# A change to a kernel

A Trainium2 kernel in raw Bass. Each change is traced through the code before it is run; then its result is given, and at the end why.

## The inputs

From the reference program:

~~~python
kernel_name = 'mk_conv_attn_hybrid_d2_conv_nhwc384_0b9d5f'
~~~

The reference program's inputs, by name, type and shape:

~~~text
x: float32 [8, 32, 32, 384]
L0_conv_qkv_w: float32 [384, 1152]
L0_conv_qkv_b: float32 [1152]
L0_conv_proj_w: float32 [384, 384]
L0_conv_proj_b: float32 [384]
L0_conv_rel_pos_h: float32 [63, 64]
L0_conv_rel_pos_w: float32 [63, 64]
L1_attn_Wq: float32 [384, 384]
L1_attn_Wk: float32 [384, 384]
L1_attn_Wv: float32 [384, 384]
L1_attn_Wo: float32 [384, 384]
L1_attn_bo: float32 [384]
L1_ffn_c_fc_1: float32 [1536, 32]
L1_ffn_c_fc_2: float32 [1, 12]
L1_ffn_c_proj_1: float32 [32, 1536]
L1_ffn_c_proj_2: float32 [12, 1]
~~~

## The kernel

This version passes the check below. Parts that the changes do not touch are left out, as marked.

~~~python
from contextlib import ExitStack
import concourse.bass as bass
from concourse import mybir
F32 = mybir.dt.float32
F16 = mybir.dt.float16
BF16 = mybir.dt.bfloat16
ALU = mybir.AluOpType
ACT = mybir.ActivationFunctionType
AX = mybir.AxisListType
P = 128
IMG = 32
T = IMG * IMG
NT = T // P
C = 384
NC_ = C // P
# ... lines 16 to 18 left out
BANK = 512
# ... lines 20 to 22 left out
NF = FF // P
FA, FB = 32, 12
# ... lines 25 to 50 left out
def allocate(nc, ctx, m):
    def sb(name, shape, dt):
        return ctx.enter_context(nc.sbuf_tensor(name, shape, dt))
# ... lines 54 to 64 left out
    m.c1 = sb("c1", [3 * FA, FF], F16)
    m.cp = sb("cp", [P, NF, FA], F32)
    m.cf2 = sb("cf2", [P, FB], F32)
    m.f2sum = sb("f2sum", [P, 1], F32)
    m.cp2 = sb("cp2", [P, FB], F32)
    m.spread = sb("spread", [P, FA], F32)
# ... lines 71 to 77 left out
    m.x = sb("x", [P, NT, C], F32)
    m.hT = sb("hT", [P, NC_, T], F16)
    m.lT = sb("lT", [P, NC_, T], F16)
    m.o = sb("o", [P, NT, C], F32)
    m.qa = sb("qa", [P, NH, T], F16)
    m.qb = sb("qb", [P, NH, T], F16)
    m.qc = sb("qc", [P, NH, T], F16)
    m.ka0 = sb("ka0", [P, NH, T], F16)
    m.kc = sb("kc", [P, NH, T], F16)
    m.v = sb("v", [P, NT, NH, VW], F16)
    m.p32 = sb("p32", [P, RING, 2, BANK], F32)
    m.ph = sb("ph", [P, RING, 2, BANK], F16)
    m.pl = sb("pl", [P, RING, 2, BANK], F16)
    m.stats = sb("stats", [P, NT, 6], F32)
    m.mv = sb("mv", [P, NT, 2], F32)
    m.gstats = sb("gstats", [P, 2, 6], F32)
    m.gmv = sb("gmv", [P, NC_, 2], F32)
    m.small = sb("small", [P, 6, NT], F32)
    m.ln = sb("ln", [P, 3, NT], F32)
    m.rowt = sb("rowt", [NT, P], F16)
# ... lines 98 to 103 stand in the diff
    def __init__(self, nc, ctx, m, d, norm, qkv, stored):
        self.nc, self.m, self.d, self.norm, self.qkv, self.stored = nc, m, d, norm, qkv, stored
        held = m.p32[:, :, :, :].rearrange("p a b c -> p (a b c)")[:, 0:9 * C].rearrange("p (n a b) -> p n a b", n=3, a=3)
        self.stage = [held[:, 0], held[:, 1], held[:, 2], m.x[:, 0:3, :], m.x[:, 3:6, :]]
        self.pieces = []
        w0 = d.qkv_w.rearrange("(k p) n -> p k n", p=P)
        for k in range(NC_):
            self.pieces.append((w0[:, k, :].rearrange("p (a b) -> p a b", a=3), m.wqkv_hi[0][:, k, :].rearrange("p (a b) -> p a b", a=3),
                                m.wqkv_lo[0][:, k, :].rearrange("p (a b) -> p a b", a=3)))
        for i, w in enumerate((d.wq, d.wk, d.wv)):
            self.pieces.append((w.rearrange("(k p) n -> p k n", p=P), m.wqkv_hi[1][:, :, i * C:(i + 1) * C], m.wqkv_lo[1][:, :, i * C:(i + 1) * C]))
        for n, w in enumerate((d.proj_w, d.wo)):
            self.pieces.append((w.rearrange("(k p) n -> p k n", p=P), m.wo_hi[n][:, :, :], m.wo_lo[n][:, :, :]))
        self.rel2 = m.ph[:, 0, :, :].rearrange("p a b -> p (a b)").bitcast(F32)[0:NREL, 0:4 * HD].rearrange("p (a b) -> p a b", a=4)
        self.anti = m.ph[:, 1, :, :].rearrange("p a b -> p (a b)").bitcast(F32)[0:NREL, 0:NREL]
        self.c1in = m.pl[:, 0, :, :].rearrange("p a b -> p (a b)").bitcast(F32)[:, 0:NF * FA].rearrange("p (a b) -> p a b", a=NF)
        self.cpin = m.o[0:FA, 0:4, :].rearrange("p a b -> p (a b)")
        self.relf = m.pl[:, 1, :, :].rearrange("p a b -> p (a b)").bitcast(F32)[:, 0:2 * NREL].rearrange("p (a b) -> p a b", a=2)
        self.loads = [ctx.enter_context(nc.semaphore(f"const_load{i}")) for i in range(self.NS)]
        names = ("ffn_in", "first_in", "rel_in", "biases_in", "hi_done", "lo_done", "ident_made", "group_made", "anti_made", "bv_made", "ka_made", "made",
# ... lines 124 to 139 left out
    def weight_high(self, act, i):
        _, hi, _ = self.pieces[i]
        act.wait_ge(self.loads[i % self.NS], 16 * (i // self.NS + 1))
        self.nc.scalar.activation(hi, self.stage[i % self.NS], ACT.Copy).then_inc(self.s["hi_done"], 1)
    def weight_low(self, dve, i):
        _, hi, lo = self.pieces[i]
        dve.wait_ge(self.s["hi_done"], i + 1)
        self.nc.vector.tensor_tensor(lo, self.stage[i % self.NS], hi, ALU.subtract).then_inc(self.s["lo_done"], 1)
    def scalar(self, act):
        nc, m, d, s, norm, qkv = self.nc, self.m, self.d, self.s, self.norm, self.qkv
# ... lines 150 to 157 left out
        nc.scalar.activation(m.cp[:, :, :], m.ps[:, 7, 0:NF * FA].rearrange("p (a b) -> p a b", a=NF), ACT.Copy).then_inc(s["cp_out"], 1)
# ... lines 159 to 163 left out
        for r in range(2):
            nc.scalar.activation(m.c1[r * FA:(r + 1) * FA, :], m.ps[0:FA, 1:4, :].rearrange("p a b -> p (a b)"), ACT.Copy).then_inc(s["c1_hi"], 1)
        act.wait_ge(s["biases_in"], 16 * 6)
        for i in range(2 * NPAIR):
            for parity in range(2):
                qkv.pair_high(act, i, (parity,))
# ... lines 170 to 176 left out
    def vector(self, dve):
        nc, m, s, norm, qkv = self.nc, self.m, self.s, self.norm, self.qkv
# ... lines 179 to 214 left out
        nc.vector.tensor_tensor(m.c1[2 * FA:3 * FA, :], m.ps[0:FA, 1:4, :].rearrange("p a b -> p (a b)"), m.c1[0:FA, :], ALU.subtract).then_inc(s["c1_lo"], 1)
# ... lines 216 to 230 left out
        nc.vector.reduce_sum(m.f2sum[:, :], m.cf2[:, :], AX.X).then_inc(s["const_dve"], 1)
        for i in range(4, len(self.pieces)):
            self.weight_low(dve, i)
    def gpsimd(self, pool):
        nc, m, s, norm, qkv = self.nc, self.m, self.s, self.norm, self.qkv
# ... lines 236 to 268 left out
        for n in range(0, 2 * NC_, 2):
            norm.low(pool, n)
# ... lines 271 to 276 left out
        for j in range(4):
            carve(m.spread[j * FA:(j + 1) * FA, :], ALU.not_equal, 1.0, 0, [[-1, FA]], 1, "filled" if j < 3 else "made")
        for i in range(NPAIR):
            pool.wait_ge(qkv.s["lo"], qkv.s.at("lo", 2 * i + 2))
# ... lines 281 to 284 left out
    def tensor(self, pe):
        nc, m, s, norm, qkv = self.nc, self.m, self.s, self.norm, self.qkv
# ... lines 287 to 291 left out
        for i in range(NF):
            nc.tensor.transpose(m.ps[:, 7, i * FA:(i + 1) * FA], self.cpin[:, i * P:(i + 1) * P], m.ident[0:FA, 0:FA]).then_inc(s["cp_mm"], 1)
# ... lines 294 to 302 left out
        for i in range(NF):
            nc.tensor.transpose(m.ps[0:FA, 1 + i // 4, (i % 4) * P:(i % 4 + 1) * P], self.c1in[:, i, :], m.ident[:, :]).then_inc(s["c1_mm"], 1)
        pe.wait_ge(s["lo_done"], NC_)
        for i in range(2 * NPAIR):
# ... lines 307 to 312 left out
            qkv.pair_products(pe, i, channel_ready=norm.ready if i == 0 else None)
# ... lines 314 to 328 left out
    def at(self, name, n):
        return self.image * self.each[name] + n
# ... lines 331 to 334 left out
class Norm:
    COUNTS = dict(transposed=6, copied=6, stats=6, agg=3, mean_mm=1, mean_out=1, dev=2, dev2=1, var_mm=1, var_eps=1, rstd=1, shift=1,
                  normed=6, hi=6, lo=6)
# ... lines 338 to 343 left out
        c, hf = n // 2, n % 2
        return self.m.xin[:, 4 * hf:4 * hf + 4, c * P:(c + 1) * P]
    def transposes(self, pe, n, bank):
        c, hf = n // 2, n % 2
        for t in range(4 * hf, 4 * hf + 4):
            mm = self.nc.tensor.transpose(self.m.ps[:, bank, (t % 4) * P:(t % 4 + 1) * P], self.m.xin[:, t, c * P:(c + 1) * P], self.m.ident[:, :])
        return mm
    def copy(self, act, n, bank):
        self.nc.scalar.activation(self.unit(n), tiles(self.m.ps[:, bank, :]), ACT.Copy).then_inc(self.s["copied"], 1)
    def stats(self, dve, n, bank):
        return self.nc.vector.bn_stats(self.m.gstats[:, n % 2, :], self.m.ps[:, bank, :])
# ... lines 355 to 357 left out
    def average(self, pe, bank, value):
        for i in range(NC_):
            near = [k for k in range(NC_) if abs(k - i) <= 1]
            for k in near:
                mm = self.nc.tensor.matmul(self.m.ps[:, bank, i:i + 1], self.m.group[:, k, i * P:(i + 1) * P], value(k),
                                           start=(k == near[0]), stop=(k == near[-1]))
        return mm
    def means(self, pe, bank):
        pe.wait_ge(self.s["agg"], self.s.at("agg", NC_))
        return self.average(pe, bank, lambda k: self.m.gmv[:, k, 0:1])
    def mean_out(self, dve, bank):
        return self.nc.vector.tensor_copy(self.mean_g, self.m.ps[:, bank, 0:NC_])
# ... lines 370 to 376 left out
    def variances(self, pe, bank):
        pe.wait_ge(self.s["dev2"], self.s.at("dev2", 1))
        return self.average(pe, bank, lambda k: self.tvar[:, k:k + 1])
    def eps(self, dve, bank):
        return self.nc.vector.tensor_scalar(self.veps, self.m.ps[:, bank, 0:NC_], 1e-5, None, ALU.add)
# ... lines 382 to 386 left out
    def normalise(self, act, n):
# ... lines 388 to 390 left out
        if n >= 2:
            act.wait_ge(s["lo"], s.at("lo", n - 1))
        self.nc.scalar.activation(tiles(self.held(n)), self.unit(n), ACT.Identity, scale=self.rstd[:, c:c + 1],
                                  bias=self.shift[:, c:c + 1]).then_inc(s["normed"], 1)
    def high(self, act, n):
        c, hf = n // 2, n % 2
        act.wait_ge(self.s["normed"], self.s.at("normed", n + 1))
        self.nc.scalar.activation(self.m.xin_hi(c, 4 * hf, 4 * hf + 4), tiles(self.held(n)), ACT.Copy).then_inc(self.s["hi"], 1)
    def low(self, pool, n):
        c, hf = n // 2, n % 2
        half = slice(4 * hf, 4 * hf + 4)
        pool.wait_ge(self.s["hi"], self.s.at("hi", n + 1))
        self.nc.gpsimd.tensor_tensor(self.m.xin_lo(c, 4 * hf, 4 * hf + 4), tiles(self.held(n)), self.m.xin_hi(c, 4 * hf, 4 * hf + 4),
                                     ALU.subtract).then_inc(self.s["lo"], 1)
class FirstNorm(Norm):
    COUNTS = dict(Norm.COUNTS, lo=3, lo_dve=3)
    def held(self, n):
        return (self.m.hT, self.m.lT)[n % 2][:, n // 2, :].bitcast(F32)
    def low_wait(self, eng, n):
        name = "lo" if n % 2 == 0 else "lo_dve"
# ... lines 411 to 413 left out
        self.nc.vector.tensor_scalar(tiles(self.held(n)), self.unit(n), self.rstd[:, c:c + 1], self.shift[:, c:c + 1],
                                     ALU.mult, ALU.add).then_inc(self.s["normed"], 1)
    def low(self, pool, n):
        self.subtract(pool, self.nc.gpsimd, n, "lo")
    def low_dve(self, dve, n):
        self.subtract(dve, self.nc.vector, n, "lo_dve")
    def subtract(self, eng, engine, n, name):
        c, hf = n // 2, n % 2
        half = slice(4 * hf, 4 * hf + 4)
        eng.wait_ge(self.s["hi"], self.s.at("hi", n + 1))
        engine.tensor_tensor(self.m.xin_lo(c, 4 * hf, 4 * hf + 4), tiles(self.held(n)), self.m.xin_hi(c, 4 * hf, 4 * hf + 4),
                             ALU.subtract).then_inc(self.s[name], 1)
    def ready(self, pe, c):
        for n in (2 * c, 2 * c + 1):
            self.low_wait(pe, n)
class Projections:
    COUNTS = (dict(mm=6, hi=12, lo=12, turned_hi=6, turned_lo=6, rel_mm=4, rel_hi=16, rel_lo=16, v_mm=8, v32=8, v_lo=8), dict(mm=6, hi=12, lo=12, v_mm=8, v32=8, v_lo=8))
    def __init__(self, nc, m, layer, s):
        self.nc, self.m, self.layer, self.s = nc, m, layer, s
# ... lines 433 to 440 stand in the diff
        return self.m.xin_lo(k, t0, t1) if self.layer == 0 else self.m.lT[:, k, t0 * P:t1 * P]
    def out2(self, i):
        return flat(self.m.ps[:, self.bank[i]:self.bank[i] + 2, :])
    def pair_products(self, pe, i, input_ready=None, part=(0, 2 * 3 * NC_), channel_ready=None):
        nc, m, s = self.nc, self.m, self.s
        if self.before[i] and part[0] == 0:
            pe.wait_ge(s["lo"], s.at("lo", self.before[i]))
        steps = [(w, x, k) for k in range(NC_) for w, x in ((self.wh, self.high), (self.wh, self.low), (self.wl, self.high))]
        if input_ready is None:
            order = [(n, j) for n in range(len(steps)) for j in range(2)]
        else:
            order = [(n, j) for j in range(2) for n in range(len(steps))]
        for n, j in order[part[0]:part[1]]:
            w, x, k = steps[n]
            if input_ready is not None and n % 3 == 0:
                input_ready(pe, j, k)
            if channel_ready is not None and n % 3 == 0 and j == 0:
                channel_ready(pe, k)
            mm = nc.tensor.matmul(m.ps[:, self.bank[i] + j, :], w[:, k, self.order[i] * P:(self.order[i] + 1) * P], x(k, 4 * j, 4 * j + 4),
                                  start=(n == 0), stop=(n == len(steps) - 1))
        if part[1] == len(order):
            mm.then_inc(s["mm"], 1)
    def fill(self, pe, begin, end):
        each = 2 * 3 * NC_
        for i in range(begin // each, (end - 1) // each + 1):
            self.pair_products(pe, i, part=(max(begin - i * each, 0), min(end - i * each, each)))
    def pair_high(self, act, i, heads=(0, 1)):
        nc, m, s = self.nc, self.m, self.s
        act.wait_ge(s["mm"], s.at("mm", i + 1))
        f = self.order[i]
        for e in heads:
            h = 2 * (f % NPAIR) + e
            dst = m.qa if f < NPAIR else self.ka
            if self.layer == 0:
                nc.scalar.activation(dst[own(h), slot(h), :], self.out2(i)[own(h), :], ACT.Identity, bias=m.bqk[own(h), f:f + 1]).then_inc(s["hi"], 1)
            else:
                nc.scalar.activation(dst[own(h), slot(h), :], self.out2(i)[own(h), :], ACT.Copy).then_inc(s["hi"], 1)
    def pair_low(self, dve, i, heads=(0, 1)):
        nc, m, s, layer = self.nc, self.m, self.s, self.layer
        f = self.order[i]
        for e in heads:
# ... lines 482 to 484 left out
            if layer == 0:
# ... lines 486 to 489 left out
            if layer == 0:
# ... lines 491 to 496 left out
            elif layer == 1:
                last = nc.vector.tensor_copy(self.ka[other(h), slot(h), :], src[own(h), slot(h), :])
            last.then_inc(s["lo"], 1)
    def turned(self, part, p, parity):
        src, dst = ((self.m.qa, self.m.hT), (self.m.qb, self.m.lT))[part]
# ... lines 502 to 504 left out
    def turn(self, pool, part, p, parity):
        dst, src = self.turned(part, p, parity)
        self.nc.gpsimd.tensor_scalar(dst, src, 1.0, 0.0, ALU.mult, ALU.add).then_inc(self.s[("turned_hi", "turned_lo")[part]], 1)
    def turn_all(self, pool):
        s = self.s
        for p in range(NPAIR):
            pool.wait_ge(s["lo"], s.at("lo", 2 * p + 2))
            for part in range(2):
                for parity in range(2):
                    self.turn(pool, part, p, parity)
# ... lines 515 to 533 left out
                    b = self.rel_base(parity, axis)
                    o = self.rel_out(n)[b:b + IMG, i, :].rearrange("p (s w) -> p s w", s=NPAIR)
                    x = q[rows, parity * NPAIR:(parity + 1) * NPAIR, :] if axis == 0 else turned[rows, :, :]
                    mm = nc.tensor.matmul(o, r[rows, axis, t0:t0 + IMG], x.rearrange("p s (a b) -> p s a b", a=IMG)[:, :, pos, :],
                                          start=(k == 0), stop=(k == 2), skip_group_check=True)
        mm.then_inc(s["rel_mm"], 1)
    def rel_views(self, r, buf):
        n, parity, axis = r // 4, r // 2 % 2, r % 2
        b = self.rel_base(parity, axis)
        src = self.rel_out(n)[b:b + IMG, :, :].rearrange("p i (s w) -> p i s w", s=NPAIR)
        full = buf[b:b + IMG, parity * NPAIR:(parity + 1) * NPAIR, :].rearrange("p s (h w) -> p s h w", h=IMG)
        if axis == 0:
            return src.rearrange("p i s w -> p s i w"), full[:, :, 8 * n:8 * n + 8, :]
        return src.rearrange("p i s h -> p s h i"), full[:, :, :, 8 * n:8 * n + 8]
    def rel_high(self, act, r):
        act.wait_ge(self.s["rel_mm"], self.s.at("rel_mm", r // 4 + 1))
        src, dst = self.rel_views(r, self.m.qa)
        self.nc.scalar.activation(dst, src, ACT.Copy).then_inc(self.s["rel_hi"], 1)
    def rel_low(self, dve, r):
        dve.wait_ge(self.s["rel_hi"], self.s.at("rel_hi", r + 1))
# ... lines 554 to 560 stand in the diff
        if t >= 2:
# ... lines 562 to 569 stand in the diff
    def v_high(self, act, t):
        nc, m, s = self.nc, self.m, self.s
        act.wait_ge(s["v_mm"], s.at("v_mm", t + 1))
        nc.scalar.activation(m.v[:, t, :, 0:HD], m.ps[:, 6 + t % 2, 0:C].rearrange("p (h d) -> p h d", d=HD), ACT.Copy)
        nc.scalar.activation(m.o[:, t, :], m.ps[:, 6 + t % 2, 0:C], ACT.Copy).then_inc(s["v32"], 1)
    def v_low(self, pool, t):
        pool.wait_ge(self.s["v32"], self.s.at("v32", t + 1))
        self.nc.gpsimd.tensor_tensor(self.m.v[:, t, :, HD + 1:VW], self.m.o[:, t, :].rearrange("p (h d) -> p h d", d=HD), self.m.v[:, t, :, 0:HD],
                                     ALU.subtract).then_inc(self.s["v_lo"], 1)
def flat_tile(ap):
    return ap if len(ap.shape) == 2 else ap.rearrange("p t q -> p (t q)")
class Attention:
    COUNTS = (dict(scores=48, exp=48, hi=48, pl_dve=24, pl_pool=48, pv=48, use=116, free=116, combined=6, row=96, recip=12,
                   out=12, ot_hi=6),
              dict(scores=36, exp=36, hi=36, pl_dve=18, pl_pool=36, pv=36, use=84, free=84, combined=6, row=96, recip=12,
                   out=12, ot_hi=6))
    def __init__(self, nc, m, layer, s, proj, norm=None, next_in=None):
        self.nc, self.m, self.layer, self.s, self.proj, self.norm_, self.next_in = nc, m, layer, s, proj, norm, next_in
        self.ka = m.ka0 if layer == 0 else m.qb
        self.causal = layer == 1
# ... lines 590 to 631 left out
        self.index = {}
        for u in self.prologue + [u for st in steps for u in st] + self.tail:
            self.index[u] = len(self.index)
        assert norm is None and not self.causal or self.COUNTS[layer]["use"] == len(self.index) and self.COUNTS[layer]["scores"] == self.N
        ahead = (4, 5, 0, 1, 2, 3) if self.causal else (4, 5, 2, 3)
        self.banks = [ahead[r % len(ahead)] if r < len(self.prologue) else 4 + r % 2 for r in range(len(self.index))]
        self.last_use = [max((q for q in range(r) if self.banks[q] == self.banks[r]), default=None) for r in range(len(self.index))]
        self.scores_after = [max((q for q, bank in enumerate(self.banks) if bank in (2 * i, 2 * i + 1)), default=None) for i in range(2)]
# ... lines 640 to 648 left out
        hf, _, q0 = self.groups[i % self.NG]
# ... lines 650 to 656 left out
    def bank(self, u):
        return self.banks[self.index[u]]
    def use(self, pe, u):
        nc, m, s, r = self.nc, self.m, self.s, self.index[u]
        if self.last_use[r] is not None:
            pe.wait_ge(s["free"], s.at("free", self.last_use[r] + 1))
        bank = self.bank(u)
        if u[0] == "max":
# ... lines 665 to 668 left out
            if diag:
                nc.tensor.matmul(m.ps[:, bank, w - P:w], m.identb[:, :], m.mask_qk[:, :], start=True, stop=False, skip_group_check=True)
            mm = nc.tensor.matmul(m.ps[:, bank, 0:w], m.qa[:, sl, qt * P:(qt + 1) * P], self.ka[:, sl, kh * BANK:kh * BANK + w],
                                  start=not diag, stop=True, skip_group_check=True)
        elif u[0] == "row":
            _, h = u
            pe.wait_ge(s["combined"], s.at("combined", h + 1))
            mm = nc.tensor.matmul(m.ps[0:NT, bank, 0:P], m.mxp[:, h % 2, 0, :], m.minus[:, :], start=True, stop=True, skip_group_check=True)
        elif u[0] == "unit":
            if u[1] == 0:
                pe.wait_ge(self.next_in, 16 * (self.norm_.s.image + 1))
            mm = self.norm_.transposes(pe, u[1], bank)
        elif u[0] == "mean":
            mm = self.norm_.means(pe, bank)
        elif u[0] == "variance":
            mm = self.norm_.variances(pe, bank)
        else:
            _, c, hf = u
            pe.wait_ge(s["out"], s.at("out", 4 * c + 3 + hf))
            for t in range(4 * hf, 4 * hf + 4):
                mm = nc.tensor.transpose(m.ps[:, bank, (t % 4) * P:(t % 4 + 1) * P], m.o[:, t, c * P:(c + 1) * P], m.ident[:, :])
        mm.then_inc(s["use"], 1)
    def score_tiles(self, pe, i):
        nc, m, s = self.nc, self.m, self.s
        h, g = i // self.NG, i % self.NG
        hf, kt0, q0 = self.groups[g]
# ... lines 695 to 703 left out
        for j in range(2):
            nc.tensor.matmul(outs[j], self.ka[:, sl, keys[j]], m.qa[:, sl, q], start=True, stop=False)
            if self.layer == 0:
# ... lines 707 to 715 left out
    def weighted_values(self, pe, i):
        nc, m, s = self.nc, self.m, self.s
        h, g = i // self.NG, i % self.NG
        hf, kt0, q0 = self.groups[g]
        half = 2 * h + hf
# ... lines 721 to 723 left out
        if first and half >= 2:
            pe.wait_ge(s["out"], s.at("out", half - 1))
# ... lines 726 to 728 left out
        for j in range(2):
            kt = kt0 + j
            for qt in range(q0 // P, 4 * (hf + 1)):
                if self.causal and qt < kt:
                    continue
# ... lines 734 to 739 left out
        for n, (c0, w, e, v) in enumerate(work):
            mm = nc.tensor.matmul(m.ps[:, 6 + half % 2, c0:c0 + w], e, v, start=(first and n == 0),
# ... lines 742 to 764 left out
    def high_part(self, act, i):
# ... lines 766 to 769 left out
        self.nc.scalar.activation(m.ph[:, i % RING, :, 0:w], m.p32[:, i % RING, :, 0:w], ACT.Copy).then_inc(self.s["hi"], 1)
    def ot_high(self, act, u):
        _, c, hf = u
        act.wait_ge(self.s["use"], self.s.at("use", self.index[u] + 1))
        self.nc.scalar.activation(self.m.hT[:, c, hf * BANK:(hf + 1) * BANK], self.m.ps[:, self.bank(u), :], ACT.Copy).then_inc(self.s["ot_hi"], 1)
    def scalar(self, act):
        nc, m, s = self.nc, self.m, self.s
        for i in range(self.N):
# ... lines 778 to 783 left out
            for u in self.uses_at[i]:
                if u[0] == "ot":
                    self.ot_high(act, u)
                elif u[0] == "unit":
                    act.wait_ge(s["use"], s.at("use", self.index[u] + 1))
                    self.norm_.copy(act, u[1], self.bank(u))
# ... lines 790 to 792 left out
        if self.norm_at:
            act.wait_ge(self.norm_.s["lo"], self.norm_.s.at("lo", 2 * NC_))
        for u in self.tail:
            self.ot_high(act, u)
    def release(self, dve, u):
        nc, m, s, r = self.nc, self.m, self.s, self.index[u]
        bank = self.bank(u)
        if u[0] == "max":
# ... lines 801 to 803 left out
            nc.vector.reduce_max(m.mxp[:, h % 2, kh, qt:qt + 1], m.ps[:, bank, 0:w], AX.X).then_inc(s["free"], 1)
            if n == self.NTL - 1:
                self.combine(dve, h)
        elif u[0] == "row":
# ... lines 808 to 811 left out
            nc.vector.tensor_copy(m.rowt[:, :], m.ps[0:NT, bank, 0:P]).then_inc(s["free"], 1)
        elif u[0] == "unit":
            n = u[1]
            dve.wait_ge(self.norm_.s["copied"], self.norm_.s.at("copied", n + 1))
            self.norm_.stats(dve, n, bank).then_inc(s["free"], 1)
# ... lines 817 to 819 left out
        elif u[0] == "mean":
            dve.wait_ge(s["use"], s.at("use", r + 1))
            self.norm_.mean_out(dve, bank).then_inc(s["free"], 1)
            dve.wait_ge(s["free"], s.at("free", r + 1))
            self.norm_.deviations(dve)
        elif u[0] == "variance":
            dve.wait_ge(s["use"], s.at("use", r + 1))
            self.norm_.eps(dve, bank).then_inc(s["free"], 1)
            self.norm_.shifts(dve)
        else:
            _, c, hf = u
            dve.wait_ge(s["ot_hi"], s.at("ot_hi", 2 * c + hf + 1))
            half = slice(hf * BANK, (hf + 1) * BANK)
            nc.vector.tensor_tensor(m.lT[:, c, half], m.ps[:, bank, :], m.hT[:, c, half], ALU.subtract).then_inc(s["free"], 1)
    def combine(self, dve, h):
        nc, m, s, both = self.nc, self.m, self.s, self.both
        dve.wait_ge(s["free"], s.at("free", self.index[("max", h, self.NTL - 1)] + 1))
        nc.vector.tensor_tensor(m.mxp[:, h % 2, 0, both], m.mxp[:, h % 2, 0, both], m.mxp[:, h % 2, 1, both], ALU.max).then_inc(s["combined"], 1)
    def low_part(self, eng, engine, i, sem, part):
# ... lines 839 to 842 left out
        engine.tensor_tensor(m.pl[:, i % RING, part, 0:w], m.p32[:, i % RING, part, 0:w], m.ph[:, i % RING, part, 0:w], ALU.subtract).then_inc(sem, 1)
    def normalise(self, dve, i):
        nc, m, s = self.nc, self.m, self.s
        h, g = i // self.NG, i % self.NG
        hf = self.groups[g][0]
        half = 2 * h + hf
        acc = m.ps[:, 6 + half % 2, 0:4 * (HD + 1)].rearrange("p (t c) -> p t c", c=HD + 1)
        dve.wait_ge(s["pv"], s.at("pv", i + 1))
        if half == 0:
            dve.wait_ge(self.proj.s["v_lo"], self.proj.s.at("v_lo", NT))
        nc.vector.reciprocal(m.rs[:, half % 2, :], acc[:, :, HD]).then_inc(s["recip"], 1)
        dve.wait_ge(s["recip"], s.at("recip", half + 1))
        nc.vector.tensor_tensor(m.o[:, hf * 4:(hf + 1) * 4, h * HD:(h + 1) * HD], acc[:, :, 0:HD],
                                m.rs[:, half % 2, :].unsqueeze(2).broadcast_to([P, 4, HD]), ALU.mult).then_inc(s["out"], 1)
# ... lines 857 to 872 left out
    def gpsimd(self, pool, beside):
        nc = self.nc
        for i in range(self.N):
# ... lines 876 to 878 left out
            if ("variance",) in self.uses_at[i]:
                pool.wait_ge(self.s["free"], self.s.at("free", self.index[("variance",)] + 1))
                self.norm_.root(pool)
            if i in self.norm_at:
                self.norm_.low(pool, self.norm_at[i])
    def row_in(self, sp, h):
        m = self.m
        sp.wait_ge(self.s["free"], self.s.at("free", self.index[("row", h)] + 1))
        sp.dma_start(m.qc[mrow(h):mrow(h) + 1, slot(h), :].rearrange("p (a b) -> p a b", a=NT), m.rowt[:, :]).then_inc(self.s["row"], 16)
    def outputs_ready(self, eng, c, hf):
        eng.wait_ge(self.s["free"], self.s.at("free", self.index[("ot", c, hf)] + 1))
class OutProjection:
    BANKS = (0, 1, 2, 3, 6, 7, 0, 1)
    COUNTS = dict(biased=8, mm=8, added=8, stats=8, mv=8, eps=2, rstd=2, shift=2, normed=8)
    def __init__(self, nc, m, layer, s, attn, x_in=None):
        self.nc, self.m, self.layer, self.s, self.attn, self.x_in = nc, m, layer, s, attn, x_in
    def bias(self, pool, t):
        m = self.m
        self.nc.gpsimd.tensor_tensor(m.x[:, t, :], m.x[:, t, :], m.bo[self.layer][:, :].unsqueeze(1).broadcast_to([P, t.stop - t.start, C]),
# ... lines 898 to 903 left out
    def products(self, pe, t, channels):
        nc, m, a = self.nc, self.m, self.attn
        steps = [(x, w, k) for k in channels for x, w in ((m.hT, m.wo_hi[self.layer]), (m.hT, m.wo_lo[self.layer]), (m.lT, m.wo_hi[self.layer]))]
        if channels[0] == 0:
# ... lines 908 to 914 left out
        if channels[-1] == NC_ - 1:
            a.outputs_ready(pe, NC_ - 1, t // 4)
        for n, (x, w, k) in enumerate(steps):
            mm = nc.tensor.matmul(m.ps[:, self.BANKS[t], 0:C], x[:, k, t * P:(t + 1) * P], w[:, k, :],
                                  start=(channels[0] == 0 and n == 0), stop=(channels[-1] == NC_ - 1 and n == len(steps) - 1))
        if channels[-1] == NC_ - 1:
# ... lines 921 to 953 left out
    def norm(self, act, t, dst):
        act.wait_ge(self.s["shift"], self.s.at("shift", t // 4 + 1))
        self.nc.scalar.activation(dst[:, t, :], self.m.x[:, t, :], ACT.Identity, scale=self.m.ln[:, 1, t:t + 1],
                                  bias=self.m.ln[:, 2, t:t + 1]).then_inc(self.s["normed"], 1)
# ... lines 958 to 971 left out
        for hf in range(2):
            self.root(pool, hf)
class LayerNorm:
    BANKS = ((4, 5, 2), (3, 6, 7))
    COUNTS = dict(transposed=6, hi=6, lo=6)
# ... lines 977 to 987 left out
    def high(self, act, hf, c):
        act.wait_ge(self.s["transposed"], self.s.at("transposed", 3 * hf + c + 1))
        self.nc.scalar.activation(self.m.hT[:, c, hf * BANK:(hf + 1) * BANK], self.m.ps[:, self.BANKS[hf][c], :], ACT.Copy).then_inc(self.s["hi"], 1)
# ... lines 991 to 999 left out
    def low(self, dve, hf, c):
        half = slice(hf * BANK, (hf + 1) * BANK)
        dve.wait_ge(self.s["hi"], self.s.at("hi", 3 * hf + c + 1))
        self.nc.vector.tensor_tensor(self.m.lT[:, c, half], self.m.ps[:, self.BANKS[hf][c], :], self.m.hT[:, c, half], ALU.subtract).then_inc(self.s["lo"], 1)
    def vector(self, dve):
        for hf in range(2):
            for c in range(NC_):
                self.low(dve, hf, c)
    def ready(self, pe, j, k):
        pe.wait_ge(self.s["lo"], self.s.at("lo", 3 * j + k + 1))
class FeedForward:
    NHID = RING
    PAIRS = NF // 2
    BANKS = (6, 0)
    COUNTS = dict(scaled=8, summed=8, offset=2, x2=8, x2_t=2, x2_hi=4, x2_lo=2, up=12, act=12, each=6, o2=2, spread=2, widened=4, added=8)
    def __init__(self, nc, m, s, proj):
# ... lines 1016 to 1018 left out
        self.stack = flat(m.ph[0:3 * FA, 1, :, :])
        self.o2 = flat(m.pl[:, 0:2, :, :].rearrange("p r a b -> p r (a b)")).bitcast(F32)
    def scale(self, pool, t):
        pool.wait_ge(self.proj.s["added"], self.proj.s.at("added", t + 1))
        self.nc.gpsimd.tensor_tensor(self.scaled[:, t, :].rearrange("p (a b) -> p a b", b=FB), self.m.x[:, t, :].rearrange("p (a b) -> p a b", b=FB),
                                     self.m.cf2[:, :].unsqueeze(1).broadcast_to([P, FA, FB]), ALU.mult).then_inc(self.s["scaled"], 1)
    def sum(self, dve, t):
        dve.wait_ge(self.s["scaled"], self.s.at("scaled", t + 1))
        self.nc.vector.reduce_sum(self.x2[:, t, :], self.scaled[:, t, :].rearrange("p (a b) -> p a b", b=FB), AX.X).then_inc(self.s["summed"], 1)
    def norm(self, dve, hf):
        nc, m, s = self.nc, self.m, self.s
        half = slice(4 * hf, 4 * hf + 4)
        self.proj.shift(dve, hf)
        dve.wait_ge(self.proj.s["shift"], self.proj.s.at("shift", hf + 1))
        nc.vector.tensor_scalar(m.ln[:, 2, half], m.ln[:, 2, half], m.f2sum[:, 0:1], None, ALU.mult).then_inc(s["offset"], 1)
        dve.wait_ge(s["summed"], s.at("summed", 4 * (hf + 1)))
        dve.wait_ge(s["offset"], s.at("offset", hf + 1))
        for t in range(4 * hf, 4 * hf + 4):
            nc.vector.tensor_scalar(self.x2[:, t, :], self.x2[:, t, :], m.ln[:, 1, t:t + 1], m.ln[:, 2, t:t + 1], ALU.mult, ALU.add).then_inc(s["x2"], 1)
    def input(self, dve):
        for t in range(NT):
            self.proj.add(dve, t)
            if t >= 1:
                self.proj.aggregate(dve, t - 1)
            if t == 4:
                self.proj.eps(dve, 0)
# ... lines 1045 to 1053 stand in the diff
    def x2_transposes(self, pe, hf):
        for t in range(4 * hf, 4 * hf + 4):
            pe.wait_ge(self.s["x2"], self.s.at("x2", t + 1))
            mm = self.nc.tensor.transpose(self.m.ps[0:FA, hf, (t % 4) * P:(t % 4 + 1) * P], self.x2[:, t, :], self.m.ident[:, :])
        mm.then_inc(self.s["x2_t"], 1)
# ... lines 1059 to 1081 stand in the diff
            act.wait_ge(self.s["each"], self.s.at("each", (i - self.NHID) // 2 + 1))
        self.nc.scalar.activation(self.m.p32[:, i % self.NHID, :, :], self.m.ps[:, 0:2, :], ACT.Gelu).then_inc(self.s["act"], 1)
    def down(self, pe, n):
        m, s = self.m, self.s
        hf, f = 2 * n // self.PAIRS, 4 * n % NF
        pe.wait_ge(s["act"], s.at("act", 2 * n + 2))
        for q in range(4):
            mm = self.nc.tensor.matmul(m.ps[q * FA:(q + 1) * FA, 6 + hf, :], m.cp[:, f + q, :], m.p32[:, (2 * n + q // 2) % self.NHID, q % 2, :],
                                       start=(f == 0), stop=(f == NF - 4), skip_group_check=True)
        mm.then_inc(s["each"], 1)
    def o2_out(self, dve, hf):
        dve.wait_ge(self.s["each"], self.s.at("each", self.PAIRS // 2 * (hf + 1)))
        self.nc.vector.tensor_copy(self.o2[:, hf * BANK:(hf + 1) * BANK], self.m.ps[:, 6 + hf, :]).then_inc(self.s["o2"], 1)
    def spread(self, pe, hf):
        pe.wait_ge(self.s["o2"], self.s.at("o2", hf + 1))
        if hf == 1:
            pe.wait_ge(self.s["act"], self.s.at("act", 2 * self.PAIRS))
        for t in range(4 * hf, 4 * hf + 4):
            mm = self.nc.tensor.matmul(self.m.ps[:, self.BANKS[hf], t % 4 * FA:(t % 4 + 1) * FA], self.o2[:, t * P:(t + 1) * P], self.m.spread[:, :], start=True, stop=True)
        mm.then_inc(self.s["spread"], 1)
    def widened(self, n):
        buf = self.m.ph if n % 2 == 0 else self.m.pl
        return flat(buf[:, 2:4, :, :].rearrange("p r a b -> p r (a b)")).bitcast(F32)[:, 0:2 * C].rearrange("p (t a b) -> p t a b", t=2, b=FB)
    def widen(self, dve, n):
        hf, t = n // 2, 2 * (n % 2)
# ... lines 1107 to 1109 left out
        y = self.m.ps[:, self.BANKS[hf], t * FA:(t + 2) * FA].rearrange("p (t a) -> p t a", a=FA)
        self.nc.vector.tensor_tensor(self.widened(n), y.unsqueeze(3).broadcast_to([P, 2, FA, FB]),
                                     self.m.cp2[:, :].unsqueeze(1).unsqueeze(1).broadcast_to([P, 2, FA, FB]), ALU.mult).then_inc(self.s["widened"], 1)
    def add(self, pool, n):
        pool.wait_ge(self.s["widened"], self.s.at("widened", n + 1))
        x = self.m.x[:, 2 * n:2 * n + 2, :]
        self.nc.gpsimd.tensor_tensor(x, self.widened(n).rearrange("p t a b -> p t (a b)"), x, ALU.add).then_inc(self.s["added"], 2)
    def store(self, sp, out_ap, stored):
        for hf in range(2):
# ... lines 1119 to 1125 left out
def build(nc, x, qkv_w, qkv_b, proj_w, proj_b, rel_h, rel_w, wq, wk, wv, wo, bo, c_fc_1, c_fc_2, c_proj_1, c_proj_2, out):
# ... lines 1127 to 1133 left out
    with ExitStack() as ctx:
# ... lines 1135 to 1145 left out
        ff_s = Counters(nc, ctx, "ff", **FeedForward.COUNTS)
        work = []
        for b in range(images):
            w = Image()
            w.norm = Norm(nc, m, norm_s.of(b - 1)) if b else FirstNorm(nc, m, first_s)
            w.qkv0 = Projections(nc, m, 0, qkv0_s.of(b))
            if b == 0:
                w.qkv0.bank, w.qkv0.before = (6, 4, 2, 0, 4, 2), (0, 0, 0, 0, 4, 6)
            w.with_v = ((0,), (1,), (2,), (3,), (), (), (), ()) if b else ((), (), (0,), (1,), (2,), (3,), (), ())
            work.append(w)
        for b, w in enumerate(work):
            w.next = work[b + 1] if b + 1 < images else None
            w.attn0 = Attention(nc, m, 0, attn0_s.of(b), w.qkv0, w.next.norm if w.next else None, next_in)
            w.proj0 = OutProjection(nc, m, 0, proj0_s.of(b), w.attn0, x_in)
            w.ln = LayerNorm(nc, m, ln_s.of(b), w.proj0)
            w.qkv1 = Projections(nc, m, 1, qkv1_s.of(b))
            w.attn1 = Attention(nc, m, 1, attn1_s.of(b), w.qkv1)
            w.proj1 = OutProjection(nc, m, 1, proj1_s.of(b), w.attn1)
            w.ff = FeedForward(nc, m, ff_s.of(b), w.proj1)
        prologue = Prologue(nc, ctx, m, d, work[0].norm, work[0].qkv0, stored)
        REL_ORDER = list(range(16))
# ... lines 1167 to 1181 stand in the diff
                    if before and n == 1:
                        pe.wait_ge(before.ff.s["widened"], before.ff.s.at("widened", 4))
                    qkv0.rel_products(pe, n)
                if t == 5 and not before:
                    prologue.ready(pe)
                if t == 5:
                    pe.wait_ge(qkv0.s["rel_lo"], qkv0.s.at("rel_lo", RELS - 2))
                for u in attn0.prologue_part(t):
                    attn0.use(pe, u)
            def beside_row():
                qkv0.v_products(pe, NT - 1)
                pe.wait_ge(qkv0.s["rel_lo"], qkv0.s.at("rel_lo", RELS))
            attn0.tensor(pe, proj0.between(pe), beside_row)
            proj0.rest(pe)
            ln.tensor(pe, 0)
            qkv1.pair_products(pe, 0, ln.ready, (0, EACH // 2))
            ln.tensor(pe, 1)
            qkv1.pair_products(pe, 1, ln.ready, (0, EACH // 2))
            for i in range(2):
                qkv1.pair_products(pe, i, ln.ready, (EACH // 2, EACH))
            for i in range(2, PAIRS):
                qkv1.pair_products(pe, i)
            for t in range(NT):
                qkv1.v_products(pe, t)
                if t == 3:
                    pe.wait_ge(qkv1.s["lo"], qkv1.s.at("lo", 2 * PAIRS))
                for u in attn1.prologue_part(t):
                    attn1.use(pe, u)
            attn1.tensor(pe, proj1.between(pe))
            proj1.rest(pe)
# ... lines 1212 to 1236 stand in the diff
            for t in range(NT):
                qkv0.v_high(act, t)
                for n in w.with_v[t]:
                    for r in range(4 * n, 4 * n + 4):
                        qkv0.rel_high(act, r)
            attn0.scalar(act)
            ln.scalar(act)
            for i in range(PAIRS):
                qkv1.pair_high(act, i)
# ... lines 1246 to 1262 stand in the diff
                qkv0.rel_low(dve, r)
            for u in attn0.prologue:
                attn0.release(dve, u)
            def after_row():
                for r in REL_ORDER[-2:]:
                    qkv0.rel_low(dve, r)
            attn0.vector(dve, after_row)
            proj0.vector(dve)
            ln.vector(dve)
            for i in range(PAIRS):
                qkv1.pair_low(dve, i)
            for u in attn1.prologue:
                attn1.release(dve, u)
            attn1.vector(dve)
            ff.input(dve)
# ... lines 1278 to 1286 stand in the diff
            low(4, (0,))
            ff.widen(dve, 0)
            ff.widen(dve, 1)
            low(4, (1,))
            low(5, (0,))
            ff.o2_out(dve, 1)
            low(5, (1,))
            ff.widen(dve, 2)
            ff.widen(dve, 3)
        def gpsimd(pool, w):
            qkv0, attn0, proj0, qkv1, attn1, proj1, ff = w.qkv0, w.attn0, w.proj0, w.qkv1, w.attn1, w.proj1, w.ff
            for t in range(NT):
                qkv0.v_low(pool, t)
            attn0.gpsimd(pool, proj0.bias_tiles)
            proj0.gpsimd(pool)
            pool.wait_ge(proj0.s["normed"], proj0.s.at("normed", NT))
            proj1.bias(pool, slice(0, NT))
            for t in range(NT):
                qkv1.v_low(pool, t)
            attn1.gpsimd(pool, None)
            for t in range(NT):
                ff.scale(pool, t)
# ... lines 1309 to 1311 left out
            if w.next:
                w.next.qkv0.turn_all(pool)
            for n in range(4):
                ff.add(pool, n)
        def sync(sp, b, w):
# ... lines 1317 to 1319 left out
            if w.next:
                sp.wait_ge(w.qkv0.s["v_mm"], w.qkv0.s.at("v_mm", NT))
# ... lines 1322 to 1326 left out
            w.ff.store(sp, out_tiles[b], stored)
# ... lines 1328 to 1371 left out
~~~

## The check

Each version is built for the chip and then run in the instruction-level simulator with its race detector on. The run must end, and the outputs must be finite and agree with the reference within bounds. A version can fail by a data race, a semaphore race, a deadlock, NaN or inf, wrong values, a read of memory that it has not written, or a refusal by the build. The simulator fills memory that was never written with NaN and refuses most reads of bytes that still belong to an earlier tile.

## Change 1, to the kernel above

~~~diff
--- before.py
+++ after.py
@@ -98,6 +98,7 @@
     m.mxp = sb("mxp", [P, 2, 2, NT], F32)
     m.minus = sb("minus", [P, P], F32)
     m.rs = sb("rs", [P, 2, 4], F32)
+    m.idle = sb("idle", [P, 1], F32)
     m.ps = ctx.enter_context(nc.psum_tensor("ps", [P, 8, BANK], F32))
 class Prologue:
     NS = 5
@@ -433,8 +434,8 @@
         self.wh, self.wl = m.wqkv_hi[layer], m.wqkv_lo[layer]
         self.ka = m.ka0 if layer == 0 else m.qb
         self.order = (0, 1, 2, 3, 4, 5) if layer == 0 else (0, 3, 1, 4, 2, 5)
-        self.bank = (6, 4, 2, 4, 2, 4) if layer == 0 else (0, 2, 4, 6, 0, 2)
-        self.before = (0, 0, 0, 4, 6, 8) if layer == 0 else (0, 0, 0, 0, 2, 4)
+        self.bank = (4, 6, 2, 4, 2, 4) if layer == 0 else (0, 2, 4, 6, 0, 2)
+        self.before = (0, 0, 0, 2, 6, 8) if layer == 0 else (0, 0, 0, 0, 2, 4)
     def high(self, k, t0, t1):
         return self.m.xin_hi(k, t0, t1) if self.layer == 0 else self.m.hT[:, k, t0 * P:t1 * P]
     def low(self, k, t0, t1):
@@ -554,7 +555,7 @@
         src, hi = self.rel_views(r, self.m.qa)
         _, lo = self.rel_views(r, self.m.qb)
         self.nc.vector.tensor_tensor(lo, src, hi, ALU.subtract).then_inc(self.s["rel_lo"], 1)
-    def v_products(self, pe, t):
+    def v_products(self, pe, t, channels=range(NC_)):
         nc, m, s = self.nc, self.m, self.s
         if t == 0 and self.layer == 1:
             pe.wait_ge(s["lo"], s.at("lo", 8))
@@ -562,8 +563,12 @@
             pe.wait_ge(s["v32"], s.at("v32", t - 1))
         steps = [(x, w, k) for k in range(NC_) for x, w in ((self.high, self.wh), (self.high, self.wl), (self.low, self.wh))]
         for n, (x, w, k) in enumerate(steps):
+            if k not in channels:
+                continue
             mm = nc.tensor.matmul(m.ps[:, 6 + t % 2, 0:C], flat_tile(x(k, t, t + 1)), w[:, k, 2 * C:3 * C],
                                   start=(n == 0), stop=(self.layer == 1 and n == len(steps) - 1))
+        if channels[-1] < NC_ - 1:
+            return
         if self.layer == 0:
             mm = nc.tensor.matmul(m.ps[:, 6 + t % 2, 0:C], m.ones16[:, :], m.bv16[:, :], start=False, stop=True)
         mm.then_inc(s["v_mm"], 1)
@@ -1045,9 +1050,10 @@
             self.proj.statistics(dve, t)
             if t >= 2:
                 self.sum(dve, t - 2)
+            if t == 6:
+                self.norm(dve, 0)
         self.proj.aggregate(dve, NT - 1)
         self.proj.eps(dve, 1)
-        self.norm(dve, 0)
         self.sum(dve, NT - 2)
         self.sum(dve, NT - 1)
         self.norm(dve, 1)
@@ -1059,23 +1065,27 @@
     def x2_high(self, act, hf):
         half = slice(hf * BANK, (hf + 1) * BANK)
         act.wait_ge(self.s["x2_t"], self.s.at("x2_t", hf + 1))
-        for r in (0, 2):
-            self.nc.scalar.activation(self.stack[r * FA:(r + 1) * FA, half], self.m.ps[0:FA, hf, :], ACT.Copy).then_inc(self.s["x2_hi"], 1)
+        self.nc.scalar.activation(self.stack[0:FA, half], self.m.ps[0:FA, hf, :], ACT.Copy).then_inc(self.s["x2_hi"], 1)
+        act.wait_ge(self.s["x2_hi"], self.s.at("x2_hi", 2 * hf + 1))
+        self.nc.scalar.activation(self.stack[2 * FA:3 * FA, half], self.stack[0:FA, half], ACT.Copy).then_inc(self.s["x2_hi"], 1)
     def x2_low(self, dve, hf):
         half = slice(hf * BANK, (hf + 1) * BANK)
-        dve.wait_ge(self.s["x2_hi"], self.s.at("x2_hi", 2 * (hf + 1)))
+        dve.wait_ge(self.s["x2_hi"], self.s.at("x2_hi", 2 * hf + 1))
         self.nc.vector.tensor_tensor(self.stack[FA:2 * FA, half], self.m.ps[0:FA, hf, :], self.stack[0:FA, half], ALU.subtract).then_inc(self.s["x2_lo"], 1)
     def up(self, pe, i):
         m, s = self.m, self.s
         hf, f = i // self.PAIRS, 2 * (i % self.PAIRS)
         if i == 0:
             pe.wait_ge(s["x2_lo"], s.at("x2_lo", 2))
+            pe.wait_ge(s["x2_hi"], s.at("x2_hi", 4))
         else:
             pe.wait_ge(s["act"], s.at("act", i))
         for j in range(2):
             mm = self.nc.tensor.matmul(m.ps[:, j, :], m.c1[:, (f + j) * P:(f + j + 1) * P], self.stack[:, hf * BANK:(hf + 1) * BANK],
                                        start=True, stop=True)
         mm.then_inc(s["up"], 1)
+    def table(self, act):
+        self.nc.scalar.activation(self.m.idle[:, :], self.m.f2sum[:, :], ACT.Gelu)
     def gelu(self, act, i):
         act.wait_ge(self.s["up"], self.s.at("up", i + 1))
         if i >= self.NHID and i % 2 == 0:
@@ -1167,15 +1177,15 @@
         RELS = 16
         PAIRS = 2 * NPAIR
         EACH = 6 * NC_
-        FILL = (0, 6, 6, 6, 6, 6, 6, 6, 6, 6, 0, 0)
-        HIGHS = (0, 1, 4, 5, 7, 8, 10, 11)
+        FILL = (0, 5, 5, 5, 5, 5, 5, 5, 5, 5, 5, 4)
+        HIGHS = (1, 2, 4, 5, 8, 9, 11, 11)
         SPREADS = (7, 8, 9, 10)
+        SECOND = 10
         def tensor(pe, w, before):
             qkv0, attn0, proj0, ln, qkv1, attn1, proj1, ff = w.qkv0, w.attn0, w.proj0, w.ln, w.qkv1, w.attn1, w.proj1, w.ff
             for t in range(NT - 1):
-                if before and t == 0:
-                    pe.wait_ge(before.ff.s["widened"], before.ff.s.at("widened", 2))
-                qkv0.v_products(pe, t)
+                if not before or t > 0:
+                    qkv0.v_products(pe, t)
                 for n in w.with_v[t]:
                     if n == 0:
                         pe.wait_ge(qkv0.s["lo"], qkv0.s.at("lo", 2 * PAIRS))
@@ -1212,25 +1222,32 @@
             if w.next:
                 norm, after = w.next.norm, w.next.qkv0
                 pe.wait_ge(norm.s["lo"], norm.s.at("lo", 2 * NC_))
+                after.pair_products(pe, 0)
                 pe.wait_ge(proj1.s["added"], proj1.s.at("added", 6))
-                after.pair_products(pe, 0)
                 after.pair_products(pe, 1)
             pe.wait_ge(proj1.s["added"], proj1.s.at("added", NT))
             ff.x2_transposes(pe, 0)
+            if w.next:
+                after.pair_products(pe, 2, part=(0, SECOND))
             ff.x2_transposes(pe, 1)
             if w.next:
-                after.pair_products(pe, 2)
-            for i in range(2 * ff.PAIRS + 1):
-                if i < 2 * ff.PAIRS:
-                    ff.up(pe, i)
-                if i == 1 and w.next:
-                    pe.wait_ge(after.s["lo"], after.s.at("lo", 2))
-                if i < 2 * ff.PAIRS and FILL[i] and w.next:
+                after.pair_products(pe, 2, part=(SECOND, EACH))
+            for i in range(2 * ff.PAIRS):
+                ff.up(pe, i)
+                if FILL[i] and w.next:
                     after.fill(pe, 3 * EACH + sum(FILL[:i]), 3 * EACH + sum(FILL[:i + 1]))
-                if i >= 2 and i % 2 == 0:
+                if i >= 3 and i % 2 == 1:
+                    if i == 3 and w.next:
+                        pe.wait_ge(after.s["lo"], after.s.at("lo", 4))
                     ff.down(pe, i // 2 - 1)
-                if i == 8:
+                if i == 9:
                     ff.spread(pe, 0)
+            if w.next:
+                pe.wait_ge(ff.s["widened"], ff.s.at("widened", 2))
+                after.v_products(pe, 0, range(NC_ - 1))
+            ff.down(pe, ff.PAIRS - 1)
+            if w.next:
+                after.v_products(pe, 0, range(NC_ - 1, NC_))
             ff.spread(pe, 1)
         def scalar(act, w):
             qkv0, attn0, ln, qkv1, attn1, ff = w.qkv0, w.attn0, w.ln, w.qkv1, w.attn1, w.ff
@@ -1246,17 +1263,18 @@
             for t in range(NT):
                 qkv1.v_high(act, t)
             attn1.scalar(act)
+            ff.table(act)
             if w.next:
                 w.next.qkv0.pair_high(act, 0)
             ff.x2_high(act, 0)
-            ff.x2_high(act, 1)
             if w.next:
                 w.next.qkv0.pair_high(act, 1)
+            ff.x2_high(act, 1)
             for i in range(2 * ff.PAIRS):
                 ff.gelu(act, i)
-                if i in HIGHS and w.next:
-                    n = HIGHS.index(i)
-                    w.next.qkv0.pair_high(act, 2 + n // 2, (n % 2,))
+                for n in range(len(HIGHS)):
+                    if HIGHS[n] == i and w.next:
+                        w.next.qkv0.pair_high(act, 2 + n // 2, (n % 2,))
         def vector(dve, w):
             qkv0, attn0, proj0, ln, qkv1, attn1, ff = w.qkv0, w.attn0, w.proj0, w.ln, w.qkv1, w.attn1, w.ff
             for r in REL_ORDER[:-2]:
@@ -1278,9 +1296,9 @@
             def low(i, heads=(0, 1)):
                 if w.next:
                     w.next.qkv0.pair_low(dve, i, heads)
-            low(0)
             ff.x2_low(dve, 0)
             ff.x2_low(dve, 1)
+            low(0)
             for i in range(1, 4):
                 low(i)
             ff.o2_out(dve, 0)
~~~

### Trace

1. The hunks, in order.
- `m.idle` [P,1] F32 is added in SBUF, 4 bytes a partition.
- Layer-0 `bank` becomes (4,6,2,4,2,4) and `before` becomes (0,0,0,2,6,8), on qkv `lo`.
- `v_products` takes `channels`, with an early return before the bias matmul and the `v_mm` increment.
- `ff.input`: `norm(dve, 0)` moves into the loop at t == 6.
- `x2_high`: the second copy reads `stack[0:FA]`, behind a wait on `x2_hi`. `x2_low` waits for 2hf+1. `up(0)` also waits `x2_hi` 4. `table` is a new Gelu from `f2sum` to `idle`.
- FILL, HIGHS and SECOND change. `v_products(0)` of later images moves to the previous image's tail.
- The PE tail is reordered.
- ScalarE: `table` is added, `pair_high(1)` goes before `x2_high(1)`, and HIGHS may repeat.
- VectorE: `low(0)` goes after both `x2_low`.

2. Fill counts. EACH = 18, and `order` has 18 entries (9 steps × 2). FILL sums to 10×5+4 = 54 = 3×18, covering 54..108. Cumulative ends are i=1:59, 2:64, 3:69, 4:74, 7:89, 8:94, 11:108. Pair 3 ends and pair 4 starts in fill i=4. Pair 4 ends and pair 5 starts in i=8, and pair 5 ends in i=11. `mm` reaches 6 per image.

3. Banks of the pairs.
- Pair 0 is now on banks 4,5, issued with only the `norm.s["lo"]` wait. Their last users are attn1's tail `ot` uses (`4 + r % 2`), released by VectorE with `free`. `proj1.rest` waits `outputs_ready(pe, NC_ - 1, t // 4)`. `free` counts cumulatively, and `release` waits `ot_hi`, so both readers are done. The passing code put pair 1 on 4,5 with only an `added` wait in addition, and that wait concerns proj1's banks.
- Pair 1 is on 6,7. `OutProjection.BANKS` uses 6,7 for t=4,5, and `added` ≥ 6 now precedes it.
- Pair 2 is on 2,3 (t=2,3), after `added` ≥ 8.
- Pair 3 reuses 4,5 of pair 0 with `lo` ≥ 2. Pair 4 reuses pair 2's banks with 6. Pair 5 reuses pair 3's with 8.
- `down(0)` writes bank 6, held by pair 1. The wait `lo` ≥ 4 at i == 3 precedes it and also covers bank 7.

4. Can the new waits form a cycle?
- VectorE order: input, x2_low 0,1, low 0..3, o2_out(0), low(4,0), widen 0,1, low(4,1), low(5,0), o2_out(1), low(5,1), widen 2,3.
- ScalarE order: high 0, x2_high 0, high 1, x2_high 1, then gelus. Pair 2 heads follow gelu 1 and 2, pair 3 after 4 and 5, pair 4 after 8 and 9, pair 5 both after 11.
- up(0) needs x2_low(1), which needs x2_high(1), which needs x2_t 2 and high 1 (mm 2). Both are issued earlier on PE.
- i=1: `lo` 2 needs only high 0. i=3: `lo` 4 needs high 1. down(0) needs act 2.
- i=4: gelu 4 waits `each` 1 (with NHID = 4, from `buf[:, 2:4]`), given by down(0) at i=3. Pair 4 needs `lo` 6, so gelu 2. High 3 waits mm 4, which is given in fill 4 before that wait.
- Gelu 6, 8, 10 need `each` 2, 3, 4 from down at i=5, 7, 9. Down(n) at i=2n+3 needs act 2n+2, which comes from an earlier up.
- i=8: `lo` 8 needs gelu 5. High(4,0) waits mm 5, given in fill 8.
- i=9: spread(0) needs o2 1, so `each` 3 (i=7) and low 3.
- After i=11: `widened` 2 needs low(4,0) and spread(0). Down(5) needs act 12, and gelu 11 precedes the mm 6 waits.
- o2_out(1) needs `each` 6 and low(5,0). Spread(1) follows it. Every wait has an earlier producer.

5. Split `v_products(0)` in bank 6. Spread(0) wrote bank 6 and widen 0,1 read it, so `widened` ≥ 2 moved with the block. Steps n=0..5 run with start at n=0. Down(5) (hf = 10//6 = 1) writes bank 7, f=8, with no start. The Trainium skill's page "PSUM — Partial Sum Buffer" says a start clears bits only in its own bank, so the two open groups are independent. Steps 6..8 plus the bias matmul finish the group, and `channels[-1]` = 2 lets `v_mm` increment once. Concurrent reads are o2_out(1) on bank 7, gelu on banks 0,1, and the high and low parts of pairs 4 and 5 on banks 2 to 5, all different banks.

6. Was another order lost with the move? `v_high(0)` writes `m.o[:, 0]` and `m.v` once `v_mm` ≥ 1. It sits on ScalarE after gelu 11 and waits behind `widened` 2, as before. The previous order also had spread(1)'s waits (o2 2) ahead of it. The definitions of `scaled` and `x2` are left out. Their printed readers (`sum`, `norm`, `x2_transposes`) precede widen and up(0), so they are covered. `v_products(1)` writes bank 7 after spread(1), which waits o2 2, as before.

7. `norm(dve, 0)` at t == 6. It waits `summed` ≥ 4. Sums 0..4 are issued at t=2..6, before it. `shift(0)` needs the root after `eps(0)` at t == 4. The GpSimd lines that call root (1309–1311) are left out. The printed loop calls `ff.scale` for all t, and scale(7) waits `added` ≥ 8. Add(7) comes from VectorE at t=7, which is now behind norm(0). If root(0) comes only after scale(7), then shift(0) waits rstd, root waits behind scale(7), scale(7) waits add(7), and add(7) waits behind shift(0).

8. Testing step 7. The indentation of 1309–1311 is unknown, and these lines directly follow the loop body. The placement of `eps(dve, 0)` at t == 4 only gains anything if root(0) runs inside the loop. A root inside the loop at t ≤ 6 needs `added` ≤ 7, and add(6) precedes norm(0). The deciding lines are left out, so the cycle is not shown. Data side: norm(0) touches `ln` columns 0..3 and `x2` tiles 0..3, while later eps(1) and sums touch the other half.

9. `x2_high`. The second copy reads `stack[0:32]` after waiting `x2_hi` ≥ 2hf+1, attached to the first copy. It writes partitions 64..95, an F16 to F16 copy with the same values. `x2_low` reads the PSUM bank after the only ScalarE read of it. It writes partitions 32..63 while ScalarE writes 64..95, and both only read 0..31. `up(0)` overwrites banks 0,1 after `x2_lo` 2 and reads the stack after `x2_hi` 4. For hf=1, the value 3 is reached only after ScalarE has passed 1 and issued the second copy. All increments come from ScalarE, whose queue the same PSUM page calls strict FIFO.

10. `table`. It reads `f2sum`, which VectorE writes in the prologue with `const_dve`. No direct wait is printed, but `weight_low` follows it on VectorE, and ScalarE has passed many later VectorE-derived waits by then. `idle` is written once per image and never read, with many semaphore waits between the writes. Operands are F32 SBUF and legal. It sits between `ot_high` and `pair_high`, with no shared bytes.

11. Weighing. No fault is certain from the printed lines. The one open hazard is the possible deadlock of step 7, which depends on unseen lines. The riskiest new access that is printed is `v_products(0)` writing bank 6, closed by `pe.wait_ge(ff.s["widened"], ff.s.at("widened", 2))`. The forecast is a pass.

Verdict before the run: it passes the check (chance of passing: 66 in 100).

### Result

The version passed the check. It also gave the right result on a Trainium2 chip.

## Why change 1 passed

A near version failed with a data race:

~~~text
PsumBankConflict: PSUM bank conflict (core 0): DVE READ(ps) and the earlier Activation READ(ps) both use PSUM bank 0, partitions 0-31, and nothing orders them: the earlier instruction is Activation instruction #324 and engine DVE is only synchronized with Activation instructions through #323.
Prior Instruction I-35039 : ACT Activation out=[dt.float16@ph_set+263168:[[4096, 32], [1, 512]]] in=[dt.float32@ps_set:[[4096, 32], [1, 512]], 0, 1, 0] func=ActivationFunctionType.Copy  update:S[ff_x2_hi]++1
[cut]
~~~

From that version to this one:

~~~diff
--- before.py
+++ after.py
@@ -1066,6 +1066,7 @@
         half = slice(hf * BANK, (hf + 1) * BANK)
         act.wait_ge(self.s["x2_t"], self.s.at("x2_t", hf + 1))
-        for r in (0, 2):
-            self.nc.scalar.activation(self.stack[r * FA:(r + 1) * FA, half], self.m.ps[0:FA, hf, :], ACT.Copy).then_inc(self.s["x2_hi"], 1)
+        self.nc.scalar.activation(self.stack[0:FA, half], self.m.ps[0:FA, hf, :], ACT.Copy).then_inc(self.s["x2_hi"], 1)
+        act.wait_ge(self.s["x2_hi"], self.s.at("x2_hi", 2 * hf + 1))
+        self.nc.scalar.activation(self.stack[2 * FA:3 * FA, half], self.stack[0:FA, half], ACT.Copy).then_inc(self.s["x2_hi"], 1)
     def x2_low(self, dve, hf):
         half = slice(hf * BANK, (hf + 1) * BANK)
~~~

The easiest place to break was the hand-over between `x2_high` and `x2_low`. The change lowers the VectorE wait to `self.s.at("x2_hi", 2 * hf + 1)`, so `x2_low` may start after the first copy alone. The rule comes from the Trainium skill's page "PSUM — Partial Sum Buffer": two engines on one bank × quadrant at once collide, reads against reads included. The message agrees with it.

The change holds because only the first copy reads `self.m.ps[0:FA, hf, :]`. The second copy reads `self.stack[0:FA, half]` in SBUF, behind `act.wait_ge(self.s["x2_hi"], self.s.at("x2_hi", 2 * hf + 1))`.

The near version kept `for r in (0, 2)`, so both copies read the bank. The message names an Activation Copy with `S[ff_x2_hi]++1` on bank 0, partitions 0-31, as #324, while DVE is synchronized only through #323. That is the second copy of `hf` = 0, one increment past the wait. The DVE read is likely `x2_low`; the message is cut there. In the original kernel the same loop was protected by the wait for `2 * (hf + 1)`, which covered both copies. The near version on a chip: not run.

The trace in hindsight. The forecast was right. Step 9 decided it: "`x2_low` reads the PSUM bank after the only ScalarE read of it" is the property the near version lacked. Recounted, one clause of step 4 is too strong: `lo` 2 does not need only high 0, because `low(0)` now stands behind `x2_low(1)` on VectorE and so also needs high 1 and `x2_high(1)`. `up(0)` has already waited for those on PE, so no cycle follows and the conclusion stands.

The pass settles the deadlock doubt of steps 7 and 8, which rested on the left-out GpSimd lines; the placement of the root there was a guess. Step 3 leaned on left-out lines of `proj1.rest` and `attn1.vector`, step 4 inferred NHID = 4, step 6 lacked the definitions of `scaled` and `x2`, and step 10 argued the `f2sum` order without a printed wait. Step 11 named `v_products(0)` on bank 6 as the riskiest access; the near version broke on bank 0, at the second copy of `x2_high`, instead.

To carry over. When a wait on a counted semaphore is lowered so that one engine starts earlier, list the producer's instructions past the new count and check that none of them still touches the same PSUM bank × quadrant with nothing else to order it, reads included.
